# Transformer block: rotary causal grouped-query attention and gated feed-forward with residuals

A Trainium2 kernel in raw Bass, and a series of changes to it. Each change is traced through the code, then its result is given.

Each engine runs its own program through the same list of phases, and counting semaphores order every hand-over between engines and DMAs. Attention has 16 groups (two batches, eight key heads); `ORDER` interleaves 48 maxima units, 40 score heads, 10 value units and two turns per group, with the maxima and turns running a group ahead. TensorE writes maxima units into four PSUM banks; VectorE reduces them, GpSimd splits the result into two bf16 parts, TensorE turns them, ScalarE copies them to `shift_t`, and SP loads them into extra rows of `q`. The score heads rotate over three banks, ScalarE takes their exponentials into five `probs` tiles, and the value units sum them. A maxima unit or turn uses one of the four banks again only after `wait_bank` has seen its earlier user taken; a score bank waits for `exp_done`.

## The inputs

The reference program's inputs, by name, type and shape:

~~~text
L0_attn_x: float32 [2, 1024, 256]
L0_attn_Wq: float32 [256, 256]
L0_attn_bq: float32 [256]
L0_attn_Wk: float32 [256, 64]
L0_attn_bk: float32 [64]
L0_attn_Wv: float32 [256, 64]
L0_attn_bv: float32 [64]
L0_attn_Wo: float32 [256, 256]
L0_attn_bo: float32 [256]
L0_ffn_w_gate: float32 [256, 1024]
L0_ffn_w_up: float32 [256, 1024]
L0_ffn_w_down: float32 [1024, 256]
~~~

## The kernel

This version passes the check below. Parts that the changes do not touch are left out, as marked.

~~~python
import concourse.bass as bass
from concourse import mybir
from collections import namedtuple
from contextlib import ExitStack
F32 = mybir.dt.float32
F32R = mybir.dt.float32r
BF16 = mybir.dt.bfloat16
ALU = mybir.AluOpType
ACT = mybir.ActivationFunctionType
P = 128
EPS = 1e-5
ROPE_BASE = 10000.0
MASKED = -1.0e30
LOWEST = -3.0e38
def wait_apart(engine, sem, value, passed):
    engine.wait_ge(sem, value)
    engine.sem_inc(passed, 1)
def make_identity(pool, ident, signal):
    pool.memset(ident[:], 0.0).then_inc(signal, 1)
    pool.wait_ge(signal, 1)
    pool.affine_select(out=ident[:], in_=ident[:], compare_op=ALU.not_equal, fill=1.0, base=0,
                       pattern=[[-1, P]], channel_multiplier=1).then_inc(signal, 1)
# ... lines 23 to 26 left out
    def _(pe):
        for phase in phases:
            phase.tensor(pe)
    @block.scalar
    def _(act):
        for phase in phases:
            phase.scalar(act)
    @block.vector
    def _(dve):
        for phase in phases:
            phase.vector(dve)
    @block.gpsimd
    def _(pool):
        for phase in phases:
            phase.gpsimd(pool)
    @block.sync
    def _(sp):
        for phase in phases:
            phase.sync(sp)
class Region:
    def __init__(self, nc, at):
        self.nc, self.at = nc, at
    def take(self, name, shape, dt, over=None):
        if over is not None:
            return self.nc.alloc_sbuf_tensor_at(name, shape, dt, offset=over)
        size = 2 if dt == BF16 else 4
        for n in shape[1:]:
            size *= n
        at = self.at
        self.at += -(-size // 32) * 32
        return self.nc.alloc_sbuf_tensor_at(name, shape, dt, offset=at)
class Homes:
    def __init__(self, usual, homes):
        self.usual, self.homes = usual, homes
    def take(self, name, shape, dt):
        return self.homes.get(name, self.usual).take(name, shape, dt)
def next_free(nc):
    return -(-nc.sbuf_base // 32) * 32
def banks(nc, groups):
    with ExitStack() as listed:
        return [[listed.enter_context(nc.psum_tensor(name, shape, F32)) for name, shape in group] for group in groups]
class NormedChunks:
    def __init__(self, nc, ctx, tag, x, ident, N, keep_all=False, region=None, xt_ps=None):
# ... lines 70 to 74 left out
        TPC, C, KT = self.TPC, self.C, self.KT
        def sb(name, shape, dt):
            if region is not None:
                return region.take(f"{tag}_{name}", shape, dt)
            return ctx.enter_context(nc.sbuf_tensor(f"{tag}_{name}", shape, dt))
        def sem(name):
            return ctx.enter_context(nc.semaphore(f"{tag}_{name}"))
# ... lines 82 to 90 left out
        self.xt_ps = xt_ps if xt_ps is not None else ctx.enter_context(nc.psum_tensor(f"{tag}_xt_ps", [P, KT, N], F32))
# ... lines 92 to 101 left out
    def kept(self, c, t, tiles=1):
        return bass.ds(c * self.TPC + t, tiles) if self.keep_all else slice(t, t + tiles)
    def x_tile(self, c, t):
        return self.x[:, bass.ds((c * self.TPC + t) % self.TILES, 1), :].rearrange("p a c -> p (a c)")
    def statistics(self, dve, c):
# ... lines 107 to 110 left out
        for t in range(self.TPC):
            wait_apart(dve, self.stats_step, c * self.TPC + t + 1, self.passed)
            last = dve.bn_aggr(self.mean_var[:, self.kept(c, t), :].rearrange("p a c -> p (a c)"),
                               self.stats[:, t, :])
        last.then_inc(self.stats_ready, 1)
    def exponents(self, pool):
        pool.memset(self.minus_half[:], -0.5).then_inc(self.var_ready, 1)
    def inverse_deviation(self, pool, c):
        wait_apart(pool, self.stats_ready, c + 1, self.passed)
        tiles = self.kept(c, 0, self.TPC)
        pool.tensor_scalar(self.var_eps[:, tiles], self.mean_var[:, tiles, 1], EPS, None, ALU.add).then_inc(self.var_ready, 1)
# ... lines 122 to 129 left out
    def transpose(self, pe, c):
        for t in range(self.TPC):
            pe.wait_ge(self.xn_ready, c * self.TPC + t + 1)
            for k in range(self.KT):
                last = pe.transpose(self.xt_ps[:, k, t * P:(t + 1) * P], self.xn[:, t, k * P:(k + 1) * P],
                                    self.ident[:])
        last.then_inc(self.xt_done, 1)
    def high_parts(self, act, c, k):
        act.wait_ge(self.xt_done, c + 1)
        act.activation(self.xt_hi[:, k, :], self.xt_ps[:, k, :], ACT.Copy).then_inc(self.hi_ready, 1)
    def low_parts(self, dve, c, k):
        dve.wait_ge(self.hi_ready, c * self.KT + k + 1)
        dve.tensor_tensor(self.xt_lo[:, k, :], self.xt_ps[:, k, :], self.xt_hi[:, k, :].bitcast(F32), ALU.subtract)\
           .then_inc(self.lo_ready, 1)
# ... lines 144 to 158 left out
class WeightLoads:
    def __init__(self, nc, ctx, tag, loads):
        self.loads = loads
        self.loaded = [ctx.enter_context(nc.semaphore(f"{tag}_loaded{n}")) for n in range(len(loads))]
        self.hi_ready = ctx.enter_context(nc.semaphore(f"{tag}_w_hi_ready"))
        self.ready = ctx.enter_context(nc.semaphore(f"{tag}_w_ready"))
    def high_parts(self, act, n):
        _, _, read, hi, _ = self.loads[n]
        act.wait_ge(self.loaded[n], 16)
        act.activation(hi, read, ACT.Copy).then_inc(self.hi_ready, 1)
    def low_parts(self, dve, n):
        _, _, read, hi, lo = self.loads[n]
        dve.wait_ge(self.hi_ready, n + 1)
        dve.tensor_tensor(lo, read, hi.bitcast(F32), ALU.subtract).then_inc(self.ready, 1)
    def load(self, sp, n):
        dram, tile, *_ = self.loads[n]
        sp.dma_start(tile, dram).then_inc(self.loaded[n], 16)
# ... lines 176 to 178 left out
def ffn_programs(nc, ctx, tag, x, weights, tiles, first_loads=None, out_rows=None, joined=None, follower=None):
    _, TILES, C = x.shape
    KT = C // P
    wg, wu, wd = weights
    BLKS = wd[0].shape[1]
    J = 4
    N = 512
    TPC = N // P
    CHUNKS = TILES // TPC
    SPARSIFY_STEPS = 10
    HALVES = 2
    TPH = TPC // HALVES
    LAST = (CHUNKS * BLKS - 1) * J
    assert BLKS == 2 and CHUNKS >= 3
    def sb(name, shape, dt):
        return tiles.region.take(f"{tag}_{name}", shape, dt)
    def sem(name):
        return ctx.enter_context(nc.semaphore(f"{tag}_{name}"))
# ... lines 197 to 226 left out
    def before(c, blk):
        return (c, 0) if blk else (c - 1, 1)
    def tensor(pe):
        def gate_up(c, blk, j, first):
            i = j % 2
            if first and j == 1 and joined:
# ... lines 233 to 242 left out
            else:
                for w, ps in zip((wg, wu), gu[i]):
                    for k in range(KT):
                        last = normed.products(pe, c, k, [[part[:, k, blk, j, :] for part in w]], [ps[:]],
                                               first_use=(blk == 0 and j == 0 and w is wg))
                    last.then_inc(gate_done if w is wg else up_done, 1)
        def down_tile(blk, j, t):
            rows = slice(t * P, (t + 1) * P)
# ... lines 251 to 270 left out
        def last_down():
            for half in range(HALVES):
                for j in range(J):
                    pe.wait_ge(hi_ready, LAST + half * J + j + 1)
                    pe.wait_ge(lo_ready, LAST + half * J + j + 1)
                    for t in range(half * TPH, (half + 1) * TPH):
                        down_tile(BLKS - 1, j, t)
                pe.drain().then_inc(y_done, 1)
        def stage(c, blk, hidden=True, multiply=True, first=False, more=True):
            for j in range(J):
                if hidden:
# ... lines 282 to 315 left out
    def scalar(act):
        def high_part(c, blk, j):
            if j == 0:
                act.wait_ge(hs_free, c * BLKS + blk + 1)
            act.wait_ge(hs_ready, (c * BLKS + blk) * J + j + 1)
            act.activation(hs_hi[:, blk, j, :], hs[:, j, :], ACT.Copy).then_inc(hi_ready, 1)
        def last_high_part(half, j):
            act.wait_ge(hs_ready, LAST + half * J + j + 1)
            cols = slice(half * TPH * P, (half + 1) * TPH * P)
            act.activation(hs_hi[:, BLKS - 1, j, cols], hs[:, j, cols], ACT.Copy).then_inc(hi_ready, 1)
        def stage(c, blk, hidden=True, sparse=True, more=True):
            for j in range(J):
                n = (c * BLKS + blk) * J + j + 1
# ... lines 329 to 360 left out
        if follower:
            act.wait_ge(w_loads.ready, len(w_loads.loads))
            follower.high_weights(act)
        for c in range(1, CHUNKS - 1):
# ... lines 365 to 372 left out
    def vector(dve):
# ... lines 374 to 376 left out
            def mark(instruction):
                instruction.then_inc(dve_step, 1)
            def wait_step(n):
                dve.wait_ge(dve_step, b * SPARSIFY_STEPS + n)
# ... lines 381 to 408 left out
        def low_part(blk, j):
            dve.wait_ge(hi_ready, LAST - J + j + 1)
            dve.tensor_tensor(hs_lo[:, blk, j, :], hs[:, j, :], hs_hi[:, blk, j, :].bitcast(F32), ALU.subtract).then_inc(lo_ready, 1)
        def last_keep(half, j):
            op, bound = (ALU.is_le, 0.0) if j % 2 else (ALU.is_ge, 1.0)
            dve.wait_ge(dve_step, (CHUNKS * BLKS - 1) * SPARSIFY_STEPS + 7 + j)
            cols = slice(half * TPH * P, (half + 1) * TPH * P)
            dve.scalar_tensor_tensor(out=hs[:, j, cols], in0=rank[:, j, cols], scalar=bound, in1=h[:, BLKS - 1, j, cols],
                                     op0=op, op1=ALU.mult).then_inc(hs_ready, 1)
        def last_low_part(half, j):
            dve.wait_ge(hi_ready, LAST + half * J + j + 1)
            cols = slice(half * TPH * P, (half + 1) * TPH * P)
            dve.tensor_tensor(hs_lo[:, BLKS - 1, j, cols], hs[:, j, cols], hs_hi[:, BLKS - 1, j, cols].bitcast(F32),
                              ALU.subtract).then_inc(lo_ready, 1)
        def last_add(half):
            dve.wait_ge(y_done, CHUNKS + half)
            tiles = slice(half * TPH, (half + 1) * TPH)
            rows = x[:, bass.ds((CHUNKS - 1) * TPC + half * TPH, TPH), :].rearrange("p t c -> p (t c)")
            dve.scalar_tensor_tensor(out=rows, in0=y_ps[:, tiles, :].rearrange("p t c -> p (t c)"), scalar=0.5, in1=rows,
                                     op0=ALU.mult, op1=ALU.add).then_inc(y_added, 1)
        def add_down(c):
            dve.wait_ge(y_done, c + 1)
            rows = x[:, bass.ds(c * TPC, TPC), :].rearrange("p t c -> p (t c)")
            dve.scalar_tensor_tensor(out=rows, in0=y_ps[:].rearrange("p t c -> p (t c)"), scalar=0.5, in1=rows,
                                     op0=ALU.mult, op1=ALU.add).then_inc(y_added, 1)
        def stage(c, blk, hidden=True, sparse=True, add=True, more=True, extra={}):
            for j in range(J):
                if hidden:
# ... lines 437 to 520 left out
    def sync(sp):
# ... lines 522 to 528 left out
        if out_rows is not None:
            for n in range(CHUNKS - 1 + HALVES):
                sp.wait_ge(y_added, n + 1)
                half = n - CHUNKS + 1
                rows = bass.ds(n * TPC, TPC) if half < 0 else bass.ds((CHUNKS - 1) * TPC + half * TPH, TPH)
                sp.dma_start(out_rows[:, rows, :], x[:, rows, :]).then_inc(stored, 16)
            sp.wait_ge(stored, (CHUNKS - 1 + HALVES) * 16)
        if follower:
            sp.wait_ge(w_loads.ready, len(w_loads.loads))
    return Programs(tensor, scalar, vector, gpsimd, sync)
def qkv_programs(nc, ctx, x, normed, FIRST, w_raw, raw_loaded, bias_cols, bv_row, cos_t, sin_t, q_rows, k_rows, v, group_rows, region, qk_ps, hooks):
    N = 512
    B_T = x.shape[1] * P
    CHUNKS = B_T // N
    QM = 2
    UNITS = QM + 1
    _, KVH, _, HD = v.shape
    KV = KVH * HD
    def sb(name, shape, dt):
        return region.take(f"qkv_{name}", shape, dt)
    def sem(name):
        return ctx.enter_context(nc.semaphore(f"qkv_{name}"))
    TPC, KT = normed.TPC, normed.KT
# ... lines 552 to 554 left out
    T = group_rows.T
# ... lines 556 to 563 left out
    def first_scores(pe):
        hooks["first_scores"](pe)
    def first_maxima(dve):
        hooks["first_maxima"](dve)
# ... lines 568 to 577 left out
    PARTS = 2
    stored = group_rows.stored
    def unit(pe, c, u, more=True):
        n = FIRST + c
        if c:
# ... lines 583 to 604 left out
    def first_units(pe):
        pe.wait_ge(w_lo_ready, 1)
        unit(pe, 0, 0)
        values(pe, 0)
        unit(pe, 0, 1)
    def second_tiles(pe):
        pe.wait_ge(v_ready, 1)
        normed.transpose(pe, FIRST + 1)
# ... lines 613 to 621 left out
    def high_weights(act):
        act.wait_ge(raw_loaded, 16)
        act.activation(w_hi[:], w_raw, ACT.Copy).then_inc(w_hi_ready, 1)
    def low_weights(dve):
        dve.wait_ge(w_hi_ready, 1)
        dve.tensor_tensor(w_lo[:], w_raw, w_hi[:].bitcast(F32), ALU.subtract).then_inc(w_lo_ready, 1)
    def scalar(act):
        def high(c, u):
            n = c * UNITS + u
            act.wait_ge(turned_ready, n + 1)
            act.wait_ge(stored[u][0], 16 * c)
            act.activation(parts[:, u, 0, :], turned[:, u, :], ACT.Copy).then_inc(hi_ready, 1)
        def chunk(c, last=False):
            for u in range(UNITS):
# ... lines 636 to 646 left out
        chunk(CHUNKS - 1, last=True)
    def turn(dve, c, u):
        n = c * UNITS + u
        dve.wait_ge(qk_done, n + 1)
# ... lines 651 to 658 left out
    def take_values(dve, c):
        dve.wait_ge(v_done, c + 1)
        dve.tensor_tensor(v[:, :, bass.ds(c * TPC, TPC), :], v_ps.rearrange("p t (h d) -> p h t d", d=HD),
                          bv[:].rearrange("p (h d) -> p h d", d=HD)[:, :, None, :].to_broadcast([P, KVH, TPC, HD]),
                          ALU.add).then_inc(v_ready, 1)
    def first_half(dve, c):
        if c + 1 < CHUNKS:
            normed.normalise(dve, FIRST + c + 1)
        turn(dve, c, 0)
        take_values(dve, c)
# ... lines 669 to 678 left out
    def second_chunk(dve):
        normed.statistics(dve, FIRST + 1)
        dve.wait_ge(tables_loaded, 4 * 16)
        first_half(dve, 0)
    def vector(dve):
        second_half(dve, 0)
        for c in range(1, CHUNKS):
            first_half(dve, c)
            second_half(dve, c)
    def gpsimd(pool):
        def add_turned(c, u):
            pool.wait_ge(by_ready, c * UNITS + u + 1)
            pool.tensor_tensor(turned[:, u, :], by_cos[:, u, :], by_sin[:, u, :], ALU.add).then_inc(turned_ready, 1)
# ... lines 692 to 707 left out
    def sync(sp):
# ... lines 709 to 712 left out
        def store(c):
            tokens = bass.ds(c * N, N)
            for u in range(UNITS):
                for part, ready in enumerate((hi_ready, lo_ready)):
                    rows = (q_rows[u * P:(u + 1) * P, PARTS * part:PARTS * (part + 1), tokens] if u < QM
                            else k_rows[:, part::PARTS, tokens])
                    src = parts[:rows.shape[0], u, part, :].bitcast(F32)
                    sp.wait_ge(ready, c * UNITS + u + 1)
                    sp.dma_start(rows, src[:, None, :].to_broadcast([rows.shape[0], PARTS, N]))\
                      .then_inc(stored[u][part], 16)
        FIRST_BATCH = T // N
# ... lines 724 to 728 left out
        for c in range(FIRST_BATCH, CHUNKS):
            store(c)
            if c == FIRST_BATCH:
                group_rows.copy_s(sp, 0)
                sp.wait_ge(group_rows.filled, 4)
                group_rows.load_m(sp, 1)
    def banks_free(pe, bank):
        if bank == "m":
            pe.wait_ge(v_ready, CHUNKS)
# ... lines 738 to 741 left out
class GroupRows:
    LOADS = 2
    LANE = 64
    def __init__(self, nc, ctx, region, q_rows, k_rows, T, HD):
        HEADS, KVH = q_rows.shape[0] // HD, k_rows.shape[0] // HD
# ... lines 747 to 756 left out
        self.filled = ctx.enter_context(nc.semaphore("rows_filled"))
        self.s_loaded = [ctx.enter_context(nc.semaphore(f"s_loaded{e}")) for e in range(2)]
        self.m_loaded = [ctx.enter_context(nc.semaphore(f"m_loaded{e}")) for e in range(2)]
        self.stored = [[ctx.enter_context(nc.semaphore(f"rows_stored{u}_{part}")) for part in range(2)] for u in range(3)]
    def wait_stored(self, sp, chunks):
        for sems in self.stored:
            for sem in sems:
                sp.wait_ge(sem, 16 * chunks)
    def fill_q(self, pool, e):
        pool.memset(self.q[e][:].rearrange("p h t -> p (h t)").bitcast(F32), 0.0).then_inc(self.filled, 1)
    def fill_k(self, pool, e):
        pool.memset(self.k[e][:].bitcast(F32), -1.0).then_inc(self.filled, 1)
    def copy_s(self, sp, g):
        e = g % 2
        sp.wait_ge(self.m_loaded[e], 16 * self.LOADS * (g // 2 + 1))
        for tile in (self.q[e], self.k[e]):
            sp.dma_start(tile[self.s_rows].bitcast(F32), tile[self.m_rows].bitcast(F32)).then_inc(self.s_loaded[e], 16)
# ... lines 774 to 780 left out
class Output:
    def __init__(self, nc, ctx, late, hole, x, wo_rows, inverse_rows, KVH, QPK, HD, T, N, y_banks):
        self.x, self.wo_rows, self.KVH, self.QPK, self.HD, self.T, self.N = x, wo_rows, KVH, QPK, HD, T, N
        _, TILES, C = x.shape
# ... lines 785 to 788 left out
        KT = self.KT
        assert QPK * 32 == P and KT == 2 and TILES * P == 2 * T
        tokens = TILES * P
        def sem(name):
            return ctx.enter_context(nc.semaphore(f"out_{name}"))
# ... lines 794 to 823 left out
    def direct(self, g):
        return g // self.KVH == 1 and g % self.KVH >= self.KVH // 2
    def stores(self, g):
        return sum(2 * self.QPK if self.direct(n) else self.QPK + 1 for n in range(g % 2, g + 1, 2))
    def wait_stored(self, engine, g, qc):
        engine.wait_ge(self.stored[g % 2][qc], 16 * self.stores(g))
    def columns(self, b, qc):
        return slice(b * self.T + qc * self.N, b * self.T + (qc + 1) * self.N)
    def den_row(self, b, k, qc):
        return (qc * self.HEADS + k * self.PER_K) if b == 0 else (self.QC * self.HEADS + qc * self.PER_K)
    def store(self, queue, sums, g, qc, numerators=True, denominators=True):
        b, head = g // self.KVH, g % self.KVH * self.QPK
        k, first = head // self.PER_K, head % self.PER_K
        cols, HD, stored = self.columns(b, qc), self.HD, self.stored[g % 2][qc]
        for h in range(self.QPK):
            rows = slice((first + h) * HD, (first + h + 1) * HD)
            if self.direct(g) and denominators:
                queue.dma_start(self.den[rows, k, cols], sums[qc][32 * h + HD:32 * h + 2 * HD]).then_inc(stored, 16)
            if numerators:
                queue.dma_start(self.num[rows, k, cols], sums[qc][32 * h:32 * h + HD]).then_inc(stored, 16)
        if not self.direct(g):
            row = self.den_row(b, k, qc) + first
            queue.dma_start(self.den_rows[row:row + self.QPK], sums[qc][HD:P:32]).then_inc(stored, 16)
    def invert(self, dve, b, piece):
        if piece == 0:
            for g in ((self.KVH - 2, self.KVH - 1) if b == 0 else (self.KVH + self.KVH // 2 - 2, self.KVH + self.KVH // 2 - 1)):
                for qc in range(self.QC):
                    self.wait_stored(dve, g, qc)
        first = self.QC * self.HEADS
        rows = self.den_rows[0:first] if b == 0 else self.den_rows[first:first + self.QC * self.PER_K]
        part = rows[:, piece * self.PIECE:(piece + 1) * self.PIECE]
        dve.reciprocal(part, part).then_inc(self.inverted, 1)
# ... lines 856 to 869 left out
    def split(self, pool, n):
# ... lines 871 to 874 left out
        num, hi = self.num[:, k, cols], self.at_hi[:, k, cols]
        pool.tensor_tensor(num, num, self.den[:, k, cols], ALU.mult).then_inc(self.quotient_ready, 1)
        pool.wait_ge(self.quotient_ready, n + 1)
        pool.tensor_copy(hi, num).then_inc(self.hi_ready, 1)
        pool.wait_ge(self.hi_ready, n + 1)
        pool.tensor_tensor(self.at_lo[:, k, cols], num, hi.bitcast(F32), ALU.subtract).then_inc(self.lo_ready, 1)
    def split_weights(self, pool):
        pool.wait_ge(self.wo_loaded, 16)
        pool.tensor_copy(self.wo[0][:], self.wo_raw[:]).then_inc(self.wo_hi_ready, 1)
        pool.wait_ge(self.wo_hi_ready, 1)
        pool.tensor_tensor(self.wo[1][:], self.wo_raw[:], self.wo[0][:].bitcast(F32), ALU.subtract).then_inc(self.wo_lo_ready, 1)
# ... lines 886 to 892 left out
    def last_split(self, dve, qc):
        cols = self.columns(1, qc)
        num, hi = self.num[:, 1, cols], self.at_hi[:, 1, cols]
        dve.wait_ge(self.last_inverted, self.PIECES * (qc + 1))
        dve.tensor_tensor(num, num, self.den[:, 1, cols], ALU.mult).then_inc(self.last_quotient, 1)
        dve.wait_ge(self.last_quotient, qc + 1)
        dve.tensor_copy(hi, num).then_inc(self.last_hi_ready, 1)
        dve.wait_ge(self.last_hi_ready, qc + 1)
        dve.tensor_tensor(self.at_lo[:, 1, cols], num, hi.bitcast(F32), ALU.subtract).then_inc(self.last_lo_ready, 1)
    def project(self, pe, pair):
        b, qc = divmod(pair // 2, self.QC)
        if pair == 0:
            pe.wait_ge(self.wo_lo_ready, 1)
        pe.wait_ge(self.lo_ready, len(self.EARLY) if b else self.KT * (qc + 1))
        if b == 1:
            pe.wait_ge(self.last_lo_ready, qc + 1)
        if pair >= 2:
            pe.wait_ge(self.y_added, pair - 1)
        for half in range(2):
            rows = slice((2 * pair + half) * P, (2 * pair + half + 1) * P)
# ... lines 913 to 918 left out
        last.then_inc(self.y_done, 1)
    def add(self, dve, pair, x_biased):
        dve.wait_ge(x_biased, 2 * pair + 2)
        dve.wait_ge(self.y_done, pair + 1)
        rows = self.x[:, 2 * pair:2 * pair + 2, :].rearrange("p t c -> p (t c)")
        dve.tensor_tensor(rows, self.y_ps[pair % 2][:].rearrange("p t c -> p (t c)"), rows, ALU.add).then_inc(self.y_added, 1)
def attention_programs(nc, ctx, group_rows, v, region, s_ps, m_ps, o_ps, output, normed, ident_bf, x, bo_row, T, HD, earlier):
    q, k, m_loaded = group_rows.q, group_rows.k, group_rows.m_loaded
    s_lane, m_lane = group_rows.s_lane, group_rows.m_lane
    ROWS = group_rows.ROWS
    SHIFT = 2
    KVH = v.shape[1]
    B = x.shape[1] * P // T
    GROUPS = B * KVH
    QPK = group_rows.QPK
    KB = T // P
    N = 512
    QC = T // N
    TPC = N // P
    SCALE = 1.0 / float(HD) ** 0.5
    assert QPK == 4 and QC == 2 and GROUPS % 2 == 0 and ROWS + SHIFT <= group_rows.LANE
    S_UNITS = []
# ... lines 941 to 945 left out
    SU = len(S_UNITS)
    SPAN = [slice(min(at for *_, at in pieces), N) for _, pieces in S_UNITS]
    MASKS = [[at for kb, _, _, at in pieces if kb >= TPC * qc] for qc, pieces in S_UNITS]
    DIAGONAL = [u for u in range(SU) if MASKS[u]]
    CHUNK_FIRST = [[q for q, _ in S_UNITS].index(qc) for qc in range(QC)]
    CHUNK_LAST = [first - 1 for first in CHUNK_FIRST[1:]] + [SU - 1]
    M_UNITS = [(t, h, kc, min(N, (t + 1) * P - kc * N)) for t in range(KB) for kc in range(t // TPC + 1)
               for h in range(QPK)]
    MU = len(M_UNITS)
    MU_HALF = TPC * QPK
    halves = [sorted(half, key=lambda unit: -unit[3]) for half in (M_UNITS[:MU_HALF], M_UNITS[MU_HALF:])]
    M_UNITS = [half.pop(-(i % 2)) for half in halves for i in range(len(half))]
    AHEAD = 2
    M_BANKS = 4
    S_BANKS = 3
    LAST = GROUPS - 1
    ORDER = ("msmssmvsmmmsmsvsmmsmtmsmmmssmsmvs"
             "mmmssmsmvsmsmmsvmssmmsvmsmsmsvmsm"
             "ssmmsssmvssmmmtmsvmmmssmsmvmsmssmm")
    FIRST_MAXIMA = 16
    FIRST_TURNS = (26, 11)
    LEAD_IN = 1
    FIRST_HEADS = (AHEAD + LEAD_IN) * QPK
    assert [ORDER.count(kind) for kind in "smtv"] == [SU * QPK, MU, QC, SU]
    def steps(g):
        count = dict.fromkeys("smtv", 0)
        for kind in ORDER:
            n = count[kind]
            count[kind] += 1
            if kind == "s":
                n += (g * SU + AHEAD) * QPK
                taken = not FIRST_HEADS <= n < GROUPS * SU * QPK
            elif kind == "m":
                n += (g + 1) * MU + FIRST_MAXIMA
                taken = n >= GROUPS * MU
            elif kind == "t":
                n += (g + 1) * QC
                taken = n >= GROUPS * QC
            else:
                n += g * SU
                taken = n < LEAD_IN
            if not taken:
                yield kind, n
    first_steps = [*(("m", n) for n in range(FIRST_TURNS[0])), ("t", 0), *(("m", n) for n in range(FIRST_TURNS[0], MU + FIRST_TURNS[1])),
                   ("t", 1), *(("m", n) for n in range(MU + FIRST_TURNS[1], MU + FIRST_MAXIMA))]
    RING = first_steps + [step for g in range(GROUPS) for step in steps(g) if step[0] in "mt"]
    BANK = {step: i % M_BANKS for i, step in enumerate(RING)}
    BANK_USER = dict(zip(RING[M_BANKS:], RING))
    def sb(name, shape, dt):
        return region.take(f"att_{name}", shape, dt)
    def sem(name):
        return ctx.enter_context(nc.semaphore(f"att_{name}"))
    vs = [sb(f"vs{e}", [P, KB, 32], F32) for e in range(2)]
    probs = [sb(f"probs{i}", [P, QPK, N], F32) for i in range(5)]
    causal = sb("causal", [P, N], F32)
    scratch = [sb(f"scratch{i}", [P, N], BF16) for i in range(M_BANKS)]
    maxima = sb("maxima", [P, QPK, KB, QC], F32)
    top = sb("top", [P, TPC, QPK], F32)
    shift = [sb(f"shift{i}", [P, TPC, QPK, SHIFT], BF16) for i in range(QC)]
    shift_rows = sb("shift_t", [32 * (QC - 1) + QPK * SHIFT, N], F32R)
    shift_t = [shift_rows[32 * qc:32 * qc + QPK * SHIFT] for qc in range(QC)]
    sums = [sb(f"sums{qc}", [P, N], F32) for qc in range(QC)]
    bo = sb("bo", [P, x.shape[2]], F32)
    t_ps = [ps[:QPK * SHIFT, :N // 2].bitcast(BF16) for ps in m_ps]
    masks_ready = sem("masks_ready")
    ones_ready = sem("ones_ready")
    s_loaded = group_rows.s_loaded
    shift_loaded = [sem(f"shift_loaded{i}") for i in range(QC)]
    bo_loaded = sem("bo_loaded")
    v_staged = sem("v_staged")
    m_done = sem("m_done")
    m_taken = sem("m_taken")
    top_ready = sem("top_ready")
    high_ready = sem("high_ready")
    shift_ready = sem("shift_ready")
    t_done = sem("t_done")
    shift_t_ready = sem("shift_t_ready")
    s_done = sem("s_done")
    exp_done = sem("exp_done")
    masked = sem("masked")
    pv_done = sem("pv_done")
    o_taken = sem("o_taken")
    passed = sem("passed")
    x_biased = sem("x_biased")
    banks_free, v_ready = earlier
    WEIGHTS_AT = 2
    FIRST_SCORES = M_BANKS
    S_FROM = 38
    STAGE_AT = LEAD_IN
    assert FIRST_HEADS <= (MU - S_FROM + 1) // 2 + FIRST_TURNS[1]
    PAIR_AFTER = {1: 0, 2: 1, 5: 2, 6: 3}
    TURN_AFTER = 7
    INVERT = {GROUPS // 2 + 2: 0, GROUPS // 2 + 6: 1}
    INVERT_AT = (6, 12, 18, 24)
    SPLIT = {GROUPS // 2 + 3: (0, 1), GROUPS // 2 + 4: (2, 3), GROUPS // 2 + 6: (4, 5)}
    def wait_bank(pe, step):
        if step in BANK_USER:
            kind, n = BANK_USER[step]
            pe.wait_ge(m_taken if kind == "m" else shift_t_ready, n + 1)
    def maximum_scores(pe, n):
        g, m = divmod(n, MU)
        t, h, kc, cols = M_UNITS[m]
        if m == 0:
            pe.wait_ge(m_loaded[g % 2], 16 * 2 * (g // 2 + 1))
        wait_bank(pe, ("m", n))
        pe.matmul(m_ps[BANK["m", n]][:, :cols], q[g % 2][m_lane, h, t * P:(t + 1) * P],
                      k[g % 2][m_lane, kc * N:kc * N + cols],
                  start=True, stop=True).then_inc(m_done, 1)
    def turn_shift(pe, n):
        pe.wait_ge(shift_ready, n + 1)
        wait_bank(pe, ("t", n))
        for t in range(TPC):
            last = pe.transpose(t_ps[BANK["t", n]][:, t * P:(t + 1) * P],
                                shift[n % QC][:, t, :, :].rearrange("p h s -> p (h s)"), ident_bf[:])
        last.then_inc(t_done, 1)
    def first_scores(pe):
        banks_free(pe, "m")
        for n in range(FIRST_SCORES):
            maximum_scores(pe, n)
    def tensor(pe):
        def s_head(n):
            g, u, h = n // (SU * QPK), n // QPK % SU, n % QPK
            qc, pieces = S_UNITS[u]
            if h == 0 and u == 0:
                pe.wait_ge(s_loaded[g % 2], 16 * 2 * (g // 2 + 1))
            if h == 0 and u in CHUNK_FIRST:
                pe.wait_ge(shift_loaded[qc], 16 * QPK * (g + 1))
            if n >= S_BANKS:
                pe.wait_ge(exp_done, n - S_BANKS + 1)
            for kb, q0, w, at in pieces:
                last = pe.matmul(s_ps[n % S_BANKS][:, at:at + w], k[g % 2][s_lane, kb * P:(kb + 1) * P],
                                 q[g % 2][s_lane, h, qc * N + q0:qc * N + q0 + w], start=True, stop=True)
            last.then_inc(s_done, 1)
        def value_unit(g, u):
            qc, pieces = S_UNITS[u]
            n = g * SU + u
            if u == 0:
                pe.wait_ge(v_staged, g + 1)
            if u in CHUNK_FIRST:
                pe.wait_ge(o_taken, QC * g + qc)
            pe.wait_ge(exp_done, QPK * (n + 1))
            if u in DIAGONAL:
                pe.wait_ge(masked, g * sum(map(len, MASKS)) + sum(map(len, MASKS[:u + 1])))
            for kb, q0, w, at in pieces:
                for h in range(QPK):
                    last = pe.matmul(o_ps[32 * h:32 * (h + 1), q0:q0 + w], vs[g % 2][:, kb, :],
                                     probs[u % len(probs)][:, h, at:at + w],
                                     start=(u in CHUNK_FIRST), stop=(u in CHUNK_LAST), skip_group_check=True)
            last.then_inc(pv_done, 1)
        def group(g):
            for kind, n in steps(g):
                if kind == "s":
                    s_head(n)
                elif kind == "m":
                    maximum_scores(pe, n)
                elif kind == "t":
                    turn_shift(pe, n)
                else:
                    u = n % SU
                    value_unit(g, u)
                    if g == LAST and u in PAIR_AFTER:
                        if PAIR_AFTER[u] == 0:
                            pe.wait_ge(m_taken, GROUPS * MU)
                            pe.wait_ge(shift_t_ready, GROUPS * QC)
                        output.project(pe, PAIR_AFTER[u])
                    if g == LAST and u == TURN_AFTER:
                        normed.transpose(pe, 0)
# ... lines 1113 to 1122 left out
                if heads < FIRST_HEADS:
                    s_head(heads)
                    heads += 1
        for u in range(LEAD_IN):
            value_unit(0, u)
        for g in range(GROUPS):
            group(g)
    def m_unit(dve, g, m):
        t, h, kc, n = M_UNITS[m]
        bank = BANK["m", g * MU + m]
        top_of = maxima[:, h, t, kc:kc + 1]
        wait_apart(dve, m_done, g * MU + m + 1, passed)
        if kc == t // TPC:
            dve.tensor_tensor_reduce(out=scratch[bank][:, :n], in0=m_ps[bank][:, :n], in1=causal[:, N - n:], scale=1.0,
                                     scalar=LOWEST, op0=ALU.add, op1=ALU.max, accum_out=top_of).then_inc(m_taken, 1)
        else:
            dve.tensor_reduce(top_of, m_ps[bank][:, :n], mybir.AxisListType.X, ALU.max).then_inc(m_taken, 1)
    def first_maxima(dve):
        dve.memset(maxima[:], LOWEST).then_inc(passed, 1)
        dve.wait_ge(passed, 1)
        dve.wait_ge(masks_ready, 2)
        for m in range(FIRST_SCORES):
            m_unit(dve, 0, m)
    def vector(dve):
        def join_maxima(g):
            dve.wait_ge(m_taken, (g + 1) * MU)
            dve.wait_ge(shift_ready, QC * g)
            dve.tensor_reduce(top[:], maxima[:, :, TPC:, :].rearrange("p h t k -> p t h k"), mybir.AxisListType.X, ALU.max)\
                .then_inc(top_ready, 1)
        def group(g):
            for m in range(MU):
                if g and m == 0:
                    dve.wait_ge(shift_ready, QC * (g - 1) + 1)
                if g or m >= FIRST_SCORES:
                    m_unit(dve, g, m)
                if g in INVERT and m in INVERT_AT:
                    output.invert(dve, INVERT[g], INVERT_AT.index(m))
            join_maxima(g)
        for g in range(GROUPS):
            group(g)
        output.add(dve, 0, x_biased)
        output.add(dve, 1, x_biased)
        tiles_ready(dve, 0)
        normed.statistics(dve, 0)
        normed.normalise(dve, 0)
        for piece in range(output.PIECES):
            output.last_invert(dve, 0, piece)
# ... lines 1170 to 1173 left out
    def scalar(act):
        def exponentials(n):
            u, h = n // QPK % SU, n % QPK
            if h == 0:
                act.wait_ge(pv_done, n // QPK + 1)
            act.wait_ge(s_done, n + 1)
            act.activation(probs[u % len(probs)][:, h, SPAN[u]], s_ps[n % S_BANKS][:, SPAN[u]], ACT.Exp,
                           scale=SCALE).then_inc(exp_done, 1)
        def take_shift(n):
            act.wait_ge(t_done, n + 1)
            act.wait_ge(shift_loaded[n % QC], 16 * QPK * (n // QC))
            act.activation(shift_t[n % QC], t_ps[BANK["t", n]], ACT.Copy).then_inc(shift_t_ready, 1)
        def take_sums(g, qc):
            act.wait_ge(pv_done, g * SU + CHUNK_LAST[qc] + 1 + len(probs))
            if g:
                output.wait_stored(act, g - 1, qc)
            act.activation(sums[qc][:], o_ps[:], ACT.Copy).then_inc(o_taken, 1)
        take_shift(0)
        for n in range(FIRST_HEADS):
            exponentials(n)
        take_shift(1)
        ended = []
        for g in range(GROUPS):
            for kind, n in steps(g):
                if kind == "s":
# ... lines 1199 to 1205 left out
        take_sums(*ended.pop())
        act.wait_ge(o_taken, QC * GROUPS)
        output.store(act, sums, LAST, QC - 1, numerators=False)
    def gpsimd(pool):
        def mask(g, u):
            wait_apart(pool, exp_done, QPK * (g * SU + u + 1), passed)
            for at in MASKS[u]:
                blk = probs[u % len(probs)][:, :, at:at + P]
# ... lines 1214 to 1220 left out
        def add_bias(g):
            tile = x[:, g:g + 1, :].rearrange("p a c -> p (a c)")
            pool.tensor_tensor(tile, tile, bo[:], ALU.add).then_inc(x_biased, 1)
        def split_maxima(g, qc):
# ... lines 1225 to 1227 left out
            else:
                pool.wait_ge(m_taken, g * MU + MU_HALF)
                whole = maxima[:, :, :TPC, 0].rearrange("p h t -> p t h")
            pool.tensor_copy(shift[qc][:, :, :, 0], whole).then_inc(high_ready, 1)
            pool.wait_ge(high_ready, QC * g + qc + 1)
            pool.tensor_tensor(shift[qc][:, :, :, 1], whole, shift[qc][:, :, :, 0], ALU.subtract)\
# ... lines 1234 to 1246 left out
        def group(g):
            for kind, n in steps(g):
                if kind == "s":
                    mask_behind(n)
                elif kind == "m" and n % MU == MU_HALF + 1:
                    split_maxima(n // MU, 0)
                elif kind == "m" and n % MU == MU - 1:
                    split_maxima(n // MU, 1)
                elif kind == "v" and n % SU == STAGE_AT and g < LAST:
                    pool.wait_ge(pv_done, g * SU + len(probs))
                    stage_values(g + 1)
        for e in range(2):
# ... lines 1259 to 1272 left out
    def before_groups(pool):
        pool.memset(causal[:], 0.0).then_inc(masks_ready, 1)
        pool.wait_ge(masks_ready, 1)
        pool.affine_select(out=causal[:, N - P:], in_=causal[:, N - P:], compare_op=ALU.is_ge, fill=MASKED, base=0,
                           pattern=[[-1, P]], channel_multiplier=1).then_inc(masks_ready, 1)
    def sync(sp):
        LOADS = group_rows.LOADS
        load_m = group_rows.load_m
        def load_shift(g, qc):
            sp.wait_ge(shift_t_ready, QC * g + qc + 1)
            for h in range(QPK):
                sp.dma_start(q[g % 2][ROWS:ROWS + SHIFT, h, qc * N:(qc + 1) * N].bitcast(F32),
                             shift_t[qc][h * SHIFT:(h + 1) * SHIFT, :].bitcast(F32)).then_inc(shift_loaded[qc], 16)
        def store_sums(g, qc):
            sp.wait_ge(o_taken, QC * g + qc + 1)
            output.store(sp, sums, g, qc, denominators=(g, qc) != (LAST, QC - 1))
        def next_m(g):
            sp.wait_ge(s_loaded[g % 2], 16 * LOADS * (g // 2 + 1))
            sp.wait_ge(m_done, MU * (g + 1))
            if g + 2 == KVH:
                group_rows.wait_stored(sp, GROUPS // KVH * QC)
            load_m(sp, g + 2)
        def group(g):
            if g < LAST:
                sp.wait_ge(s_done, QPK * SU * g)
                group_rows.copy_s(sp, g + 1)
                load_shift(g + 1, 0)
            store_sums(g, 0)
            if g < LAST:
                load_shift(g + 1, 1)
            if g + 1 in INVERT:
                output.store_inverse(sp, INVERT[g + 1])
            if g + 3 < GROUPS:
                next_m(g + 1)
            if g == WEIGHTS_AT:
                sp.dma_start(output.wo_raw[:], output.wo_rows).then_inc(output.wo_loaded, 16)
            if g + 1 in INVERT:
                output.spread(sp, INVERT[g + 1])
            store_sums(g, 1)
# ... lines 1312 to 1317 left out
    def take_bank(pe):
        pe.wait_ge(o_taken, GROUPS * QC)
    def y_free(pe):
        pe.wait_ge(output.y_added, len(PAIR_AFTER) * B)
    def project(pe, blk, j):
        pair = {(0, 0): 4, (0, 1): 5, (1, 1): 6, (1, 3): 7}.get((blk, j))
        if pair is not None:
            output.project(pe, pair)
    def fill(dve, blk, j):
        if (blk, j) == (0, 0):
            output.add(dve, 4, x_biased)
# ... lines 1329 to 1340 left out
    def tiles_ready(dve, c):
        dve.wait_ge(output.y_added, TPC // 2 * (c + 1))
    return Programs(tensor, scalar, vector, gpsimd, sync), before_groups, first_scores, first_maxima, (take_bank, y_free, project, fill, tiles_ready)
def build(nc, x_in, w_qkv, bias_cols, bv, w_o, bo, w_gate, w_up, w_down, cos_t, sin_t, out, HD=8, SPLIT=4):
    B, T, C = x_in.shape
    TILES = B * T // P
    HID = w_gate.shape[1]
    KT, BLKS, J = C // P, HID // 512, 4
    FIRST = 512 // P
    KV = bv.shape[0]
    KVH = KV // HD
    with ExitStack() as ctx:
        def sb(name, shape, dt, on=ctx):
            return on.enter_context(nc.sbuf_tensor(name, shape, dt))
# ... lines 1355 to 1363 left out
        q_rows = nc.dram_tensor("q_rows", [C, SPLIT, B * T], F32).ap()
        k_rows = nc.dram_tensor("k_rows", [KV, SPLIT, B * T], F32).ap()
        inverse_rows = nc.dram_tensor("inverse_rows", [3 * P // 4, HD, FIRST * P], F32).ap()
        N = FIRST * P
# ... lines 1368 to 1403 left out
        qkv_raw_loaded = ctx.enter_context(nc.semaphore("qkv_raw_loaded"))
        x_loads = XLoads([(x[:, :FIRST], x_rows[:, :FIRST]), (x[:, FIRST:], x_rows[:, FIRST:])],
                         ctx.enter_context(nc.semaphore("ident_ready")), ident_bf,
# ... lines 1407 to 1437 left out
def rope_tables(T, HD):
# ... lines 1439 to 1442 left out
    sin = np.repeat(np.sin(angles), 2, axis=1).T * np.tile(np.array([[-1.0], [1.0]], np.float32), (HD // 2, 1))
    return (np.ascontiguousarray(np.tile(cos, (P // HD, 1)), dtype=np.float32),
            np.ascontiguousarray(np.tile(sin, (P // HD, 1)), dtype=np.float32))
def swapped(a):
    return a.reshape(*a.shape[:-1], -1, 2)[..., ::-1].reshape(a.shape)
def kernel(**inputs):
# ... lines 1449 to 1453 left out
    B, T, C = x.shape
    HD = 8
# ... lines 1456 to 1465 left out
    args = [nc.dram_tensor(name, value.shape, mybir.dt.from_np(value.dtype), kind="ExternalInput").ap()
            for name, value in arrays.items()]
    out = nc.dram_tensor("out", x.shape, F32, kind="ExternalOutput").ap()
# ... lines 1469 to 1472 left out
~~~

## The check

Each version is built for the chip and then run in the instruction-level simulator with its race detector on. The run must end, and the outputs must be finite and agree with the reference within bounds. A version can fail by a data race (a PSUM bank conflict among them), a semaphore race, a deadlock, NaN or inf, wrong values, a read of memory that it has not written, or a refusal by the build. The simulator fills memory that was never written with NaN and refuses most reads of bytes that still belong to an earlier tile.

## Change 1, to the kernel above

~~~diff
--- before.py
+++ after.py
@@ -959,9 +959,9 @@
     M_BANKS = 4
     S_BANKS = 3
     LAST = GROUPS - 1
-    ORDER = ("msmssmvsmmmsmsvsmmsmtmsmmmssmsmvs"
-             "mmmssmsmvsmsmmsvmssmmsvmsmsmsvmsm"
-             "ssmmsssmvssmmmtmsvmmmssmsmvmsmssmm")
+    ORDER = ("mmsssmvsmmsmsmmsvmsmsmmsmsmvsmmss"
+             "mmsmvtmssmsmmmsvsmsmmsmmssvsmsmsm"
+             "smsmsvsmmssmmvtmmsmssmvmmssmmsvmsm")
     FIRST_MAXIMA = 16
     FIRST_TURNS = (26, 11)
     LEAD_IN = 1
@@ -998,12 +998,11 @@
     vs = [sb(f"vs{e}", [P, KB, 32], F32) for e in range(2)]
     probs = [sb(f"probs{i}", [P, QPK, N], F32) for i in range(5)]
     causal = sb("causal", [P, N], F32)
-    scratch = [sb(f"scratch{i}", [P, N], BF16) for i in range(M_BANKS)]
+    scratch = [sb(f"scratch{i}", [P, N], BF16) for i in range(2)]
     maxima = sb("maxima", [P, QPK, KB, QC], F32)
     top = sb("top", [P, TPC, QPK], F32)
     shift = [sb(f"shift{i}", [P, TPC, QPK, SHIFT], BF16) for i in range(QC)]
-    shift_rows = sb("shift_t", [32 * (QC - 1) + QPK * SHIFT, N], F32R)
-    shift_t = [shift_rows[32 * qc:32 * qc + QPK * SHIFT] for qc in range(QC)]
+    shift_t = [sb(f"shift_t{i}", [QPK * SHIFT, N], F32R) for i in range(QC)]
     sums = [sb(f"sums{qc}", [P, N], F32) for qc in range(QC)]
     bo = sb("bo", [P, x.shape[2]], F32)
     t_ps = [ps[:QPK * SHIFT, :N // 2].bitcast(BF16) for ps in m_ps]
@@ -1133,7 +1132,7 @@
         top_of = maxima[:, h, t, kc:kc + 1]
         wait_apart(dve, m_done, g * MU + m + 1, passed)
         if kc == t // TPC:
-            dve.tensor_tensor_reduce(out=scratch[bank][:, :n], in0=m_ps[bank][:, :n], in1=causal[:, N - n:], scale=1.0,
+            dve.tensor_tensor_reduce(out=scratch[bank % 2][:, :n], in0=m_ps[bank][:, :n], in1=causal[:, N - n:], scale=1.0,
                                      scalar=LOWEST, op0=ALU.add, op1=ALU.max, accum_out=top_of).then_inc(m_taken, 1)
         else:
             dve.tensor_reduce(top_of, m_ps[bank][:, :n], mybir.AxisListType.X, ALU.max).then_inc(m_taken, 1)
@@ -1182,7 +1181,7 @@
         def take_shift(n):
             act.wait_ge(t_done, n + 1)
             act.wait_ge(shift_loaded[n % QC], 16 * QPK * (n // QC))
-            act.activation(shift_t[n % QC], t_ps[BANK["t", n]], ACT.Copy).then_inc(shift_t_ready, 1)
+            act.activation(shift_t[n % QC][:], t_ps[BANK["t", n]], ACT.Copy).then_inc(shift_t_ready, 1)
         def take_sums(g, qc):
             act.wait_ge(pv_done, g * SU + CHUNK_LAST[qc] + 1 + len(probs))
             if g:
~~~

The change gives ORDER a new interleaving, cuts scratch to two tiles indexed by bank % 2, and makes shift_t two separate tiles instead of two slices of shift_rows. Two things are to be checked: whether any two m_unit writes to one scratch tile are ordered, and whether every turn_shift in ORDER stands where shift_ready can reach the count it waits for.

The sort by width, popped from front and back in turn, makes units 0 and 2 of `M_UNITS` the 512-column units of `t` = 3, `h` = 0 and 1. Both have `kc == t // TPC`, so both run `tensor_tensor_reduce`. Their banks are 0 and 2, and `bank % 2` sends both to all 512 columns of `scratch[0]`.

Before unit 2 VectorE waits for `m_done` >= 3. Units 0 to 3 head `RING` and have no entry in `BANK_USER`, so their matmuls waited for no `m_taken`. The ring's chain through `m_taken` and `m_done` joins steps four apart, and these are two apart. The Trainium skill's VectorE page calls the drain between instructions a gap between starts, not a visibility fence.

In `ORDER` the turns follow 19 and 38 `m` steps. The first needs the 16 units issued before its group, the second the 32nd `m`, so both counts are reachable. The two writes stay unordered, a data race. A chip's maxima would not be harmed, since each goes to its own `top_of` column.

Verdict: it fails with a data race.

Result: the version failed with a data race.

~~~text
RaceCondition: Single-core race (core 0)
WRITE(att_scratch0_113) without proper synchronization with prior op WRITE(att_scratch0_113) which is DVE instruction #312, but this WRITE is only synchronized with DVE instructions through #311.
Prior Instruction I-9504 : DVE TENSOR_TENSOR_REDUCE_ADD_MAX out=[dt.bfloat16@att_scratch0_113_set:[[512, 128], [1, 512]], dt.float32@att_maxima_115_set+6:[[64, 128], [1, 1]]] in=[dt.float32@att_m_ps0_set:[[512, 128], [1, 512]], dt.float32@att_causal_112_set:[[512, 128], [1, 512]], -300000000000000000000000000000000000000, 1] isa_opcode=174 verify=True op_name=TENSOR_TENSOR_REDUCE_ADD_MAX rd1_en=True subdim=0 shape=CustomDveShape.TTSS imm2=0.0 row=1 perf_max=0 stateful=False 
[cut]
~~~

## Change 2, to the kernel above

~~~diff
--- before.py
+++ after.py
@@ -959,9 +959,9 @@
     M_BANKS = 4
     S_BANKS = 3
     LAST = GROUPS - 1
-    ORDER = ("msmssmvsmmmsmsvsmmsmtmsmmmssmsmvs"
-             "mmmssmsmvsmsmmsvmssmmsvmsmsmsvmsm"
-             "ssmmsssmvssmmmtmsvmmmssmsmvmsmssmm")
+    ORDER = ("mmsssmvsmmsmsmmsvmsmsmmsmsmvsmmss"
+             "mmsmvtmssmsmmmsvsmsmmsmmssvsmsmsm"
+             "smsmsvsmmssmmvtmmsmssmvmmssmmsvmsm")
     FIRST_MAXIMA = 16
     FIRST_TURNS = (26, 11)
     LEAD_IN = 1
@@ -1133,7 +1133,7 @@
         top_of = maxima[:, h, t, kc:kc + 1]
         wait_apart(dve, m_done, g * MU + m + 1, passed)
         if kc == t // TPC:
-            dve.tensor_tensor_reduce(out=scratch[bank][:, :n], in0=m_ps[bank][:, :n], in1=causal[:, N - n:], scale=1.0,
+            dve.tensor_tensor_reduce(out=scratch[bank % 2][:, :n], in0=m_ps[bank][:, :n], in1=causal[:, N - n:], scale=1.0,
                                      scalar=LOWEST, op0=ALU.add, op1=ALU.max, accum_out=top_of).then_inc(m_taken, 1)
         else:
             dve.tensor_reduce(top_of, m_ps[bank][:, :n], mybir.AxisListType.X, ALU.max).then_inc(m_taken, 1)
~~~

The change gives ORDER a new interleaving and has m_unit write scratch[bank % 2], with four scratch tiles allocated as before. Two things are to be checked: whether each turn_shift in the new ORDER comes after all the maxima that its shift_ready count depends on, and whether successive tensor_tensor_reduce writes to one scratch tile are ordered when two banks share it.

`FIRST_MAXIMA` puts 16 maxima of group g + 1 ahead of group g's `ORDER`, and `split_maxima(g + 1, 0)` waits for exactly those. The second split follows `join_maxima`, which needs all 48, reached at the 32nd `m` step. The turns stand behind 19 and 38 `m` steps, so `shift_ready` can reach both counts.

Four scratch tiles exist, but `bank % 2` names only the first two. `M_UNITS` opens with `t` = 3, `h` = 0 (512 columns), then a 128-column unit, then `t` = 3, `h` = 1 (512 columns), on banks 0, 1 and 2. Units 0 and 2 therefore both write the whole of `scratch[0]`. Unit 2 waits for `m_done` >= 3, which TensorE raises without having waited for `m_taken`, because the first four entries of `RING` have no `BANK_USER`. Unit 0's completion reaches unit 2 through no semaphore.

The VectorE page of the Trainium skill denies that the drain is a visibility fence, so the overlap is a data race. The maximum itself lands in a separate `top_of` column, so a chip's maxima would not be harmed.

Verdict: it fails with a data race.

Result: the version failed with a data race.

~~~text
RaceCondition: Single-core race (core 0)
WRITE(att_scratch0_113) without proper synchronization with prior op WRITE(att_scratch0_113) which is DVE instruction #312, but this WRITE is only synchronized with DVE instructions through #311.
Prior Instruction I-9505 : DVE TENSOR_TENSOR_REDUCE_ADD_MAX out=[dt.bfloat16@att_scratch0_113_set:[[512, 128], [1, 512]], dt.float32@att_maxima_117_set+6:[[64, 128], [1, 1]]] in=[dt.float32@att_m_ps0_set:[[512, 128], [1, 512]], dt.float32@att_causal_112_set:[[512, 128], [1, 512]], -300000000000000000000000000000000000000, 1] isa_opcode=174 verify=True op_name=TENSOR_TENSOR_REDUCE_ADD_MAX rd1_en=True subdim=0 shape=CustomDveShape.TTSS imm2=0.0 row=1 perf_max=0 stateful=False 
[cut]
~~~

## Change 3, to the kernel above

~~~diff
--- before.py
+++ after.py
@@ -959,9 +959,9 @@
     M_BANKS = 4
     S_BANKS = 3
     LAST = GROUPS - 1
-    ORDER = ("msmssmvsmmmsmsvsmmsmtmsmmmssmsmvs"
-             "mmmssmsmvsmsmmsvmssmmsvmsmsmsvmsm"
-             "ssmmsssmvssmmmtmsvmmmssmsmvmsmssmm")
+    ORDER = ("smmmssvsmsmmsmvsmstmmsmssmvmsssmm"
+             "mmsmvmsmsmsmvsmsmsmvsmsmmsvsmssms"
+             "msmmmsmmsvssmmmsmvssmmmmtssmsmvsmm")
     FIRST_MAXIMA = 16
     FIRST_TURNS = (26, 11)
     LEAD_IN = 1
~~~

The change replaces ORDER with another interleaving of the same counts of s, m, t and v steps. Two things are to be checked: whether each value_unit comes early enough for the exponentials that wait on pv_done before reusing a probs tile, and whether each turn_shift comes after the maxima that split_maxima needs to raise shift_ready.

In group g the `s` step i (from 0) opens unit 10g + 2 + k at i = 4k, and `v` step j is unit 10g + j. The printed waits for a finished value unit add `len(probs)`, 5, so `act.wait_ge(pv_done, n // QPK + 1)` asks for value unit 10g + k - 3. With `S_BANKS` at 3, heads run at most two past an unfinished exponential. So `v` step j may follow at most 4j + 15 `s` steps, and needs 4(j - 1) for its own scores. The ten follow 3, 6, 11, 15, 18, 21, 24, 31, 34 and 39, inside both limits.

The turns follow 8 and 44 `m` steps. The `MU_HALF` maxima that `split_maxima(g + 1, 0)` waits for are the 16 issued before the group. The 32nd `m` step is unit 47, after which `join_maxima` has its 48 and raises `top_ready` for the second split. GpSimd's program places the splits at the 2nd and 32nd `m` steps, ahead of the turns, so no turn waits for a later TensorE step. The turns' banks go to the 12th and the 48th `m`, and the exponentials of the 8 and 36 `s` steps ahead of `take_shift` ask for no `v` step behind the turns.

Verdict: it passes the check.

Result: the version passed the check.

## Change 4, on top of change 3

~~~diff
--- before.py
+++ after.py
@@ -953,8 +953,23 @@
                for h in range(QPK)]
     MU = len(M_UNITS)
     MU_HALF = TPC * QPK
-    halves = [sorted(half, key=lambda unit: -unit[3]) for half in (M_UNITS[:MU_HALF], M_UNITS[MU_HALF:])]
-    M_UNITS = [half.pop(-(i % 2)) for half in halves for i in range(len(half))]
+    def fills(half):
+        of = {cols: [unit for unit in half if unit[3] == cols] for cols in (P, 2 * P, 3 * P, N)}
+        whole = [[unit] for unit in of[N]]
+        three_one = [list(pair) for pair in zip(of[3 * P], of[P])]
+        twos = [list(pair) for pair in zip(of[2 * P][::2], of[2 * P][1::2])]
+        shared = [three_one[0], twos[0], *three_one[1:3], twos[1], three_one[3]]
+        narrow, count = len(shared), len(whole) + len(shared)
+        for i in range(count):
+            turn = i * narrow // count != (i + 1) * narrow // count
+            yield (shared if turn else whole).pop(0)
+    M_FILLS = [*fills(M_UNITS[:MU_HALF]), *fills(M_UNITS[MU_HALF:])]
+    M_UNITS = [unit for fill in M_FILLS for unit in fill]
+    FILL_AT = [i for i, fill in enumerate(M_FILLS) for _ in fill]
+    FILL_FIRST = [FILL_AT.index(i) for i in range(len(M_FILLS))]
+    FILL_LAST = [first + len(fill) - 1 for first, fill in zip(FILL_FIRST, M_FILLS)]
+    COLUMNS = [slice(0, unit[3]) if unit is fill[0] else slice(N - unit[3], N) for fill in M_FILLS for unit in fill]
+    assert len(M_UNITS) == MU and all(sum(unit[3] for unit in fill) == N for fill in M_FILLS)
     AHEAD = 2
     M_BANKS = 4
     S_BANKS = 3
@@ -988,9 +1003,14 @@
                 yield kind, n
     first_steps = [*(("m", n) for n in range(FIRST_TURNS[0])), ("t", 0), *(("m", n) for n in range(FIRST_TURNS[0], MU + FIRST_TURNS[1])),
                    ("t", 1), *(("m", n) for n in range(MU + FIRST_TURNS[1], MU + FIRST_MAXIMA))]
-    RING = first_steps + [step for g in range(GROUPS) for step in steps(g) if step[0] in "mt"]
-    BANK = {step: i % M_BANKS for i, step in enumerate(RING)}
+    RING = [step for step in first_steps + [step for g in range(GROUPS) for step in steps(g) if step[0] in "mt"]
+            if step[0] == "t" or step[1] % MU in FILL_FIRST]
+    RING_BANK = {step: i % M_BANKS for i, step in enumerate(RING)}
     BANK_USER = dict(zip(RING[M_BANKS:], RING))
+    def turn_bank(n):
+        return RING_BANK["t", n]
+    def unit_bank(n):
+        return RING_BANK["m", n - n % MU + FILL_FIRST[FILL_AT[n % MU]]]
     def sb(name, shape, dt):
         return region.take(f"att_{name}", shape, dt)
     def sem(name):
@@ -1030,6 +1050,7 @@
     banks_free, v_ready = earlier
     WEIGHTS_AT = 2
     FIRST_SCORES = M_BANKS
+    assert FIRST_SCORES in FILL_FIRST
     S_FROM = 38
     STAGE_AT = LEAD_IN
     assert FIRST_HEADS <= (MU - S_FROM + 1) // 2 + FIRST_TURNS[1]
@@ -1041,21 +1062,24 @@
     def wait_bank(pe, step):
         if step in BANK_USER:
             kind, n = BANK_USER[step]
-            pe.wait_ge(m_taken if kind == "m" else shift_t_ready, n + 1)
+            if kind == "m":
+                pe.wait_ge(m_taken, n - n % MU + FILL_LAST[FILL_AT[n % MU]] + 1)
+            else:
+                pe.wait_ge(shift_t_ready, n + 1)
     def maximum_scores(pe, n):
         g, m = divmod(n, MU)
         t, h, kc, cols = M_UNITS[m]
         if m == 0:
             pe.wait_ge(m_loaded[g % 2], 16 * 2 * (g // 2 + 1))
         wait_bank(pe, ("m", n))
-        pe.matmul(m_ps[BANK["m", n]][:, :cols], q[g % 2][m_lane, h, t * P:(t + 1) * P],
+        pe.matmul(m_ps[unit_bank(n)][:, COLUMNS[m]], q[g % 2][m_lane, h, t * P:(t + 1) * P],
                       k[g % 2][m_lane, kc * N:kc * N + cols],
                   start=True, stop=True).then_inc(m_done, 1)
     def turn_shift(pe, n):
         pe.wait_ge(shift_ready, n + 1)
         wait_bank(pe, ("t", n))
         for t in range(TPC):
-            last = pe.transpose(t_ps[BANK["t", n]][:, t * P:(t + 1) * P],
+            last = pe.transpose(t_ps[turn_bank(n)][:, t * P:(t + 1) * P],
                                 shift[n % QC][:, t, :, :].rearrange("p h s -> p (h s)"), ident_bf[:])
         last.then_inc(t_done, 1)
     def first_scores(pe):
@@ -1129,14 +1153,15 @@
             group(g)
     def m_unit(dve, g, m):
         t, h, kc, n = M_UNITS[m]
-        bank = BANK["m", g * MU + m]
+        bank, at = unit_bank(g * MU + m), COLUMNS[m]
         top_of = maxima[:, h, t, kc:kc + 1]
-        wait_apart(dve, m_done, g * MU + m + 1, passed)
+        if m in FILL_FIRST:
+            wait_apart(dve, m_done, g * MU + FILL_LAST[FILL_AT[m]] + 1, passed)
         if kc == t // TPC:
-            dve.tensor_tensor_reduce(out=scratch[bank][:, :n], in0=m_ps[bank][:, :n], in1=causal[:, N - n:], scale=1.0,
+            dve.tensor_tensor_reduce(out=scratch[bank][:, at], in0=m_ps[bank][:, at], in1=causal[:, N - n:], scale=1.0,
                                      scalar=LOWEST, op0=ALU.add, op1=ALU.max, accum_out=top_of).then_inc(m_taken, 1)
         else:
-            dve.tensor_reduce(top_of, m_ps[bank][:, :n], mybir.AxisListType.X, ALU.max).then_inc(m_taken, 1)
+            dve.tensor_reduce(top_of, m_ps[bank][:, at], mybir.AxisListType.X, ALU.max).then_inc(m_taken, 1)
     def first_maxima(dve):
         dve.memset(maxima[:], LOWEST).then_inc(passed, 1)
         dve.wait_ge(passed, 1)
@@ -1182,7 +1207,7 @@
         def take_shift(n):
             act.wait_ge(t_done, n + 1)
             act.wait_ge(shift_loaded[n % QC], 16 * QPK * (n // QC))
-            act.activation(shift_t[n % QC], t_ps[BANK["t", n]], ACT.Copy).then_inc(shift_t_ready, 1)
+            act.activation(shift_t[n % QC], t_ps[turn_bank(n)], ACT.Copy).then_inc(shift_t_ready, 1)
         def take_sums(g, qc):
             act.wait_ge(pv_done, g * SU + CHUNK_LAST[qc] + 1 + len(probs))
             if g:
@@ -1280,9 +1305,11 @@
         load_m = group_rows.load_m
         def load_shift(g, qc):
             sp.wait_ge(shift_t_ready, QC * g + qc + 1)
-            for h in range(QPK):
-                sp.dma_start(q[g % 2][ROWS:ROWS + SHIFT, h, qc * N:(qc + 1) * N].bitcast(F32),
-                             shift_t[qc][h * SHIFT:(h + 1) * SHIFT, :].bitcast(F32)).then_inc(shift_loaded[qc], 16)
+            for lane in (s_lane, m_lane) if g == LAST else (s_lane,):
+                rows = slice(lane.start + ROWS, lane.start + ROWS + SHIFT)
+                for h in range(QPK):
+                    sp.dma_start(q[g % 2][rows, h, qc * N:(qc + 1) * N].bitcast(F32),
+                                 shift_t[qc][h * SHIFT:(h + 1) * SHIFT, :].bitcast(F32)).then_inc(shift_loaded[qc], 16)
         def store_sums(g, qc):
             sp.wait_ge(o_taken, QC * g + qc + 1)
             output.store(sp, sums, g, qc, denominators=(g, qc) != (LAST, QC - 1))
~~~

The change packs narrow maxima units in pairs into one PSUM bank, with waits per fill, and has load_shift also write the m_lane rows of q for the last group. Two things are to be checked: whether m_done and m_taken waits cover every unit of a shared bank, and whether s_head's shift_loaded count implies that the s_lane rows have landed.

Each fill adds up to 512 columns, and `COLUMNS` gives the two units of a shared fill complementary slices. `m_unit` waits at the fill's first unit for `m_done` up to `FILL_LAST`, so both matmuls are complete before either slice is read. `wait_bank` asks for `m_taken` through the former fill's last unit. The second unit's `start=True` clears only written-bits, not data, by the Trainium skill's PSUM page. Shared banks are covered.

`load_shift` now loops over two lanes when `g == LAST`. Groups 0 to 14 leave `shift_loaded[0]` at 15 · 64 = 960. Group 15 then issues four `s_lane` DMAs and four `m_lane` DMAs on that semaphore, 16 each, ending at 1088. No wait separates them. `s_head` still waits for 16 · 4 · 16 = 1024, which is any 64 of these 128 increments.

The DMA page says that DMAs in flight on one semaphore can fill each other's count. The `m_lane` transfers can thus satisfy the wait while `s_lane` rows are still missing, and the score matmul reads them: a semaphore race that is real on a chip.

Verdict: it fails with a semaphore race.

Result: the version failed with a semaphore race.

~~~text
SemaphoreRace: PE (I-5307) waits for semaphore $190 att_shift_loaded0 >= 1024, which can be met by SP (I-13137) (incremented it to 976), SP (I-13138) (incremented it to 992), SP (I-13139) (incremented it to 1008), SP (I-13140) (incremented it to 1024) and also by SP (I-13141) (incremented it to 1040), SP (I-13142) (incremented it to 1056), SP (I-13143) (incremented it to 1072), SP (I-13144) (incremented it to 1088): on hardware the wait may pass after either.
~~~
